# Merged query/key split buffer with paired stacking DMAs, and a later schedule for the value, head-transpose, divide, layer-norm and store steps

A Trainium2 kernel in raw Bass, reviewed for correctness before it was run.

## The reference

~~~python
import numpy as np
import jax
import jax.numpy as jnp
def _softmax(x, axis=-1):
    return jax.nn.softmax(x, axis=axis)
def _gelu(x):
    return jax.nn.gelu(x, approximate=True)
def _silu(x):
    return jax.nn.silu(x)
def _sigmoid(x):
    return jax.nn.sigmoid(x)
def _layernorm(x, axis=-1, eps=1e-05):
    m = jnp.mean(x, axis=axis, keepdims=True)
    v = jnp.var(x, axis=axis, keepdims=True)
    return (x - m) / jnp.sqrt(v + eps)
def _scatter_add(tgt, idx, src, axis=0):
    return tgt.at[idx].add(src)
def _segment_sum(src, seg, n):
    return jax.ops.segment_sum(src, seg, n)
kernel_name = 'mk_adj_resnorm_d1_adj_r2_406f9f'
def setup_inputs(seed: int=0):
    np.random.seed(seed)
    _w = jnp.asarray
    def _rec_inputs():
        import jax
        import jax.numpy as jnp
        _gk = jax.random.key(seed)
        x = -0.0001538 + 1 * jax.random.normal(jax.random.fold_in(_gk, 1), (32, 256, 384), jnp.float32)
        _a = jax.random.bernoulli(jax.random.fold_in(_gk, 2), 0.0078125, (32, 256, 256))
        _af = _a.astype(jnp.float32)
        _af = _af * jax.random.uniform(jax.random.fold_in(_gk, 3), (32, 256, 256), jnp.float32, 0.05, 0.999992)
        adj = _af
        return (x, adj)
    x, adj = _rec_inputs()
    def _L0_gnn_setup():
        import jax, jax.numpy as jnp
        import numpy as np
        B, N, D, H = (8, 512, 384, 12)
        HD = D // H
        def _split_heads(x):
            b, n, _ = x.shape
            return x.reshape(b, n, H, HD).transpose(0, 2, 1, 3)
        key = jax.random.key(seed)
        ks = jax.random.split(key, 10)
        input_graph = jax.random.normal(ks[0], (B, N, D), dtype=jnp.float32)
        u = jax.random.uniform(ks[1], (B, N, N), dtype=jnp.float32)
        keep = jax.random.uniform(ks[2], (B, N, N)) < 0.15
        adj = jnp.where(keep, u, 0.0)
        s = 1.0 / np.sqrt(D)
        Wq = jax.random.normal(ks[3], (D, D), dtype=jnp.float32) * s
        bq = jnp.zeros((D,), dtype=jnp.float32)
        Wk = jax.random.normal(ks[4], (D, D), dtype=jnp.float32) * s
        bk = jnp.zeros((D,), dtype=jnp.float32)
        Wv = jax.random.normal(ks[5], (D, D), dtype=jnp.float32) * s
        bv = jnp.zeros((D,), dtype=jnp.float32)
        beta = jnp.asarray(0.1, dtype=jnp.float32)
        return {'input_graph': input_graph, 'adj': adj, 'Wq': Wq, 'bq': bq, 'Wk': Wk, 'bk': bk, 'Wv': Wv, 'bv': bv, 'beta': beta}
    _L0_gnn_all = _L0_gnn_setup()
    _L0_gnn_in = {k: v for k, v in _L0_gnn_all.items() if k in ('Wq', 'bq', 'Wk', 'bk', 'Wv', 'bv', 'beta')}
    del _L0_gnn_all
    return {'x': x, 'adj': adj, 'L0_gnn_Wq': _L0_gnn_in['Wq'], 'L0_gnn_bq': _L0_gnn_in['bq'], 'L0_gnn_Wk': _L0_gnn_in['Wk'], 'L0_gnn_bk': _L0_gnn_in['bk'], 'L0_gnn_Wv': _L0_gnn_in['Wv'], 'L0_gnn_bv': _L0_gnn_in['bv'], 'L0_gnn_beta': _L0_gnn_in['beta']}
def reference(x, adj, L0_gnn_Wq, L0_gnn_bq, L0_gnn_Wk, L0_gnn_bk, L0_gnn_Wv, L0_gnn_bv, L0_gnn_beta):
    import jax
    import jax.numpy as jnp
    def _L0_gnn_ref(input_graph, adj, Wq, bq, Wk, bk, Wv, bv, beta):
        import jax, jax.numpy as jnp
        import numpy as np
        B, N, D, H = (8, 512, 384, 12)
        HD = D // H
        def _split_heads(x):
            b, n, _ = x.shape
            return x.reshape(b, n, H, HD).transpose(0, 2, 1, 3)
        q = _split_heads(input_graph @ Wq + bq)
        k = _split_heads(input_graph @ Wk + bk)
        v = _split_heads(input_graph @ Wv + bv)
        scores = jnp.einsum('bhqd,bhkd->bhqk', q, k) / jnp.sqrt(jnp.asarray(HD, input_graph.dtype))
        adj_e = adj[:, None, :, :]
        scores = scores + beta * adj_e
        scores = jnp.where(adj_e > 0, scores, jnp.asarray(-9000000000000000.0, scores.dtype))
        probs = jax.nn.softmax(scores, axis=-1)
        out = jnp.einsum('bhqk,bhkd->bhqd', probs, v)
        return out.transpose(0, 2, 1, 3).reshape(input_graph.shape[0], input_graph.shape[1], D)
    x = _layernorm(x + _L0_gnn_ref(x, adj, L0_gnn_Wq, L0_gnn_bq, L0_gnn_Wk, L0_gnn_bk, L0_gnn_Wv, L0_gnn_bv, L0_gnn_beta), axis=-1)
    return x
_drawn_inputs = setup_inputs
def setup_inputs(seed=0):
    import zlib
    import numpy as np
    out = dict(_drawn_inputs(seed))
    spreads = {'L0_gnn_bq': (0.0, 0.322), 'L0_gnn_bk': (0.0, 0.8), 'L0_gnn_bv': (0.0, 0.1)}
    factors = {}
    for name, (base, spread) in spreads.items():
        noise = np.random.default_rng([zlib.crc32(name.encode()), seed]).standard_normal(out[name].shape)
        drawn = base * np.exp(spread * noise) if base else spread * noise
        out[name] = jnp.asarray(drawn.astype(out[name].dtype))
    for name, factor in factors.items():
        out[name] = (out[name] * factor).astype(out[name].dtype)
    return out
~~~

## The kernel before

This version passed the check below.

~~~python
from contextlib import ExitStack
import concourse.bass as bass
from concourse import mybir
F32 = mybir.dt.float32
F32R = mybir.dt.float32r
I32 = mybir.dt.int32
ALU = mybir.AluOpType
ACT = mybir.ActivationFunctionType
P = 128
PARTS = 3
MASKED = -9.0e15
BIG = 3.0e38
EPS = 1e-5
RSQRT_SEED = 0x5F3759DF
NEWTON = 3
DMA = 16
def graph_attention_program(nc, x, adj, wq, bq, wk, bk, wv, bv, beta, out):
    B, N, D = x.shape
    HD = 32
    H = D // HD
    T = N // P
    C = D // P
    G = D // P
    J = P // HD
    STEPS = H
    NS = 3
    NT = 2
    NP = 8
    JOBS = 2 * G + T + C
    LOWS = 2 * G + C
    KV, KX = 2 * G, 2 * G + T
    EXPS = T * H
    PAIRS = B // 2
    x_v = x.rearrange("b (t p) d -> b p t d", p=P)
    adj_v = adj.rearrange("b (t p) k -> b p t k", p=P)
    out_v = out.rearrange("b (t p) d -> b p t d", p=P)
    ctx = ExitStack()
    with ctx:
        def sb(name, shape, dt=F32):
            return ctx.enter_context(nc.sbuf_tensor(name, shape, dt))
        def sem(name):
            return ctx.enter_context(nc.semaphore(name))
        w_raw = sb("w_raw", [P, 3, C, D])
        w_high = sb("w_high", [P, 3, C, D], F32R)
        w_low = sb("w_low", [P, 3, C, D], F32R)
        qk_bias = sb("qk_bias", [P, 2, G])
        bv_row = sb("bv_row", [P, D])
        beta_col = sb("beta_col", [P, 1])
        ident = sb("ident", [P, P])
        x_sb = sb("x_sb", [P, 2, T, D])
        adj_sb = sb("adj_sb", [P, 2, T, N])
        adj_beta = sb("adj_beta", [P, T, N])
        not_edge = sb("not_edge", [P, T, N])
        bias_sb = sb("bias_sb", [P, 2, T, N])
        x_res = sb("x_res", [P, 2, T, D])
        xt_high = sb("xt_high", [P, C, N], F32R)
        xt_low = sb("xt_low", [P, C, N], F32R)
        qk_high = sb("qk_high", [P, 2, G, N], F32R)
        qk_low = sb("qk_low", [P, 2, G, N], F32R)
        stack = sb("stack", [P, 2, 2, J, G, N], F32R)
        v_sb = sb("v_sb", [P, 2, T, D])
        neg_scores = sb("neg_scores", [P, 4, N])
        neg_max = sb("neg_max", [P, 2, T, H])
        probs = sb("probs", [P, 4, N])
        row_sum = sb("row_sum", [P, 2, T, H])
        inv_sum = sb("inv_sum", [P, 2, T, H])
        probs_t = sb("probs_t", [P, NP, T, N])
        heads_t = sb("heads_t", [P, N])
        att = sb("att", [P, 2, T, D])
        y_sb = sb("y_sb", [P, T, D])
        stats = sb("stats", [P, T, 6])
        mean_var = sb("mean_var", [P, T, 2])
        var_eps = sb("var_eps", [P, T])
        half_bits = sb("half_bits", [P, T], I32)
        rstd = sb("rstd", [P, T])
        nt_a = sb("nt_a", [P, T])
        nt_b = sb("nt_b", [P, T])
        nt_c = sb("nt_c", [P, T])
        shift = sb("shift", [P, T])
        o_sb = sb("o_sb", [P, 2, T, D])
        def bank(name):
            return ctx.enter_context(nc.psum_tensor(name, [P, 512], F32))
        s_bank = [bank(f"s_bank{n}") for n in range(NS)]
        t_bank = [bank(f"t_bank{n}") for n in range(NT)]
        o_bank = bank("o_bank")
        j_bank = [bank(f"j_bank{n}") for n in range(2)]
        w_in = sem("w_in")
        small_in = sem("small_in")
        x_in = [sem(f"x_in{n}") for n in range(2)]
        adj_in = [sem(f"adj_in{n}") for n in range(2)]
        stacked = [[sem(f"stacked_{q}{j}") for j in range(J)] for q in "qk"]
        out_done = [sem(f"out_done{n}") for n in range(2)]
        ident_zero = sem("ident_zero")
        ident_ready = sem("ident_ready")
        w_scaled = sem("w_scaled")
        w_high_ready = sem("w_high_ready")
        w_low_ready = sem("w_low_ready")
        scores_ready = sem("scores_ready")
        turned = sem("turned")
        group_ready = sem("group_ready")
        group_turned = sem("group_turned")
        job_ready = sem("job_ready")
        max_ready = sem("max_ready")
        probs_t_v = sem("probs_t_v")
        probs_t_a = sem("probs_t_a")
        low_ready = sem("low_ready")
        high_ready = sem("high_ready")
        exp_ready = sem("exp_ready")
        heads_t_ready = sem("heads_t_ready")
        inv_ready = sem("inv_ready")
        att_ready = sem("att_ready")
        not_edge_ready = sem("not_edge_ready")
        stats_ready = sem("stats_ready")
        moments_ready = sem("moments_ready")
        half_ready = sem("half_ready")
        adj_beta_ready = sem("adj_beta_ready")
        bias_ready = sem("bias_ready")
        res_ready = sem("res_ready")
        y_ready = sem("y_ready")
        var_ready = sem("var_ready")
        chain = sem("chain")
        normed = sem("normed")
        passed_v, passed_p, passed_s = sem("passed_v"), sem("passed_p"), sem("passed_s")
        CHAIN = 4 * NEWTON + 2
        def count(i, par, each, more):
            return i * (2 * each) + (par * each + more)
        def wait(eng, s, value):
            if not (isinstance(value, int) and value <= 0):
                eng.wait_ge(s, value)
        def take_wait(eng, s):
            eng.sem_inc(s, 1)
        def job_count(i, par, k):
            return count(i, par, JOBS, C + k + 1)
        def low_count(i, par, k):
            done = k + 1 if k < KV else KV if k < KX else k + 1 - T
            return count(i, par, LOWS, C + done)
        def walk(eng, batch):
            batch(0, 0)
            batch(0, 1)
            with eng.Fori(1, PAIRS - 1) as i:
                batch(i, 0)
                batch(i, 1)
            batch(PAIRS - 1, 0)
            batch(PAIRS - 1, 1)
        def is_last(i, par):
            return isinstance(i, int) and i == PAIRS - 1 and par == 1
        def is_tail(i):
            return isinstance(i, int) and i == PAIRS - 1
        def by_scalar(h):
            return h % J == 3
        def copied(n):
            if n < 0:
                v, a = copied(n + H)
                return v - copied(H)[0], a - copied(H)[1]
            a = sum(by_scalar(h) for h in range(n))
            return n - a, a
        def copy_slot_free(eng, i, par, h):
            done = (par * H + h - NP) // J + 1 - par * G
            wait(eng, group_ready, count(i, par, G, done))
        block = ctx.enter_context(nc.Block())
        @block.sync
        def _(sp):
            for n, w in enumerate((wq, wk, wv)):
                sp.dma_start(w_raw[:, n, :, :], w.rearrange("(c p) n -> p c n", p=P)).then_inc(w_in, DMA)
            def held(value):
                return value if isinstance(value, int) else sp.snap(value)
            def load_x(i, par):
                sp.dma_start(x_sb[:, par, :, :], x_v[2 * i + par]).then_inc(x_in[par], DMA)
            def load_adj(i, par):
                sp.dma_start(adj_sb[:, par, :, :], adj_v[2 * i + par]).then_inc(adj_in[par], DMA)
            load_x(0, 0)
            load_adj(0, 0)
            with nc.allow_non_contiguous_dma("a few small biases"):
                for n, b in enumerate((bq, bk)):
                    sp.dma_start(qk_bias[:, n, :], b.rearrange("(g p) -> p g", p=P)).then_inc(small_in, DMA)
                sp.dma_start(bv_row[:, :], bv.rearrange("(a d) -> a d", a=1).to_broadcast([P, D])).then_inc(small_in, DMA)
                sp.dma_start(beta_col[:, :], beta.to_broadcast([P, 1])).then_inc(small_in, DMA)
            load_x(0, 1)
            load_adj(0, 1)
            def stack_parts(i, par):
                lows = [held(low_count(i, par, G * q + G - 1)) for q in range(2)]
                multiplied = held(count(i, par, STEPS, -STEPS))
                for q in range(2):
                    wait(sp, low_ready, lows[q])
                    take_wait(sp, passed_s)
                    if q == 0:
                        wait(sp, scores_ready, multiplied)
                    for j in range(J):
                        rows = slice(HD * j, HD * (j + 1))
                        for part in range(PARTS):
                            src = qk_low if part == 2 - q else qk_high
                            sp.dma_start(stack[HD * part:HD * (part + 1), par, q, j, :, :].bitcast(F32),
                                         src[rows, q, :, :].bitcast(F32)).then_inc(stacked[q][j], DMA)
            def store(i, par):
                wait(sp, normed, count(i, par, T, T))
                sp.dma_start(out_v[2 * i + par], o_sb[:, par, :, :]).then_inc(out_done[par], DMA)
            stack_parts(0, 0)
            def batch(i, par):
                first = isinstance(i, int) and i == 0
                jobs, batches = held(job_count(i, par, -1)), held(count(i, par, 1, 1))
                if not first:
                    store(i - 1, par)
                if not is_tail(i):
                    wait(sp, job_ready, jobs)
                    take_wait(sp, passed_s)
                    wait(sp, res_ready, batches)
                    load_x(i + 1, par)
                    wait(sp, bias_ready, batches)
                    load_adj(i + 1, par)
                if not is_last(i, par):
                    stack_parts(i + par, 1 - par)
            walk(sp, batch)
            store(PAIRS - 1, 0)
            store(PAIRS - 1, 1)
            sp.wait_ge(out_done[0], DMA * PAIRS)
            sp.wait_ge(out_done[1], DMA * PAIRS)
        @block.tensor
        def _(pe):
            def turn_x(i, par, c, k, jobs_before):
                if c == 0:
                    wait(pe, x_in[par], (i + 1) * DMA)
                b = j_bank[k % 2]
                for t in range(T):
                    mm = pe.transpose(b[:, t * P:(t + 1) * P], x_sb[:, par, t, c * P:(c + 1) * P], ident[:, :])
                mm.then_inc(job_ready, 1)
            def free_bank(high, low):
                wait(pe, high_ready, high)
                wait(pe, low_ready, low)
            def project(i, par, k, ahead=True):
                b = j_bank[(C + par * JOBS + k) % 2]
                if k >= 2:
                    free_bank(job_count(i, par, k - 2), low_count(i, par, k - 2))
                else:
                    free_bank(count(i, par, JOBS, C + k - 1), count(i, par, LOWS, C + k - 1))
                if k == 0:
                    wait(pe, low_ready, count(i, par, LOWS, C))
                if k < KV:
                    q, g = k // G, k % G
                    pairs = [(wp[:, q, c, g * P:(g + 1) * P], xp[:, c, :])
                             for wp, xp in ((w_high, xt_high), (w_high, xt_low), (w_low, xt_high)) for c in range(C)]
                    n = N
                elif k < KX:
                    t = k - KV
                    pairs = [(xp[:, c, t * P:(t + 1) * P], wp[:, 2, c, :])
                             for wp, xp in ((w_high, xt_high), (w_high, xt_low), (w_low, xt_high)) for c in range(C)]
                    n = D
                else:
                    turn_x(i + par, 1 - par, k - KX, C + par * JOBS + k, None)
                    return
                for m, (w, a) in enumerate(pairs):
                    mm = pe.matmul(b[:, 0:n], w, a, start=(m == 0), stop=(m == len(pairs) - 1))
                mm.then_inc(job_ready, 1)
            def scores(i, par, h):
                g, j = h // J, h % J
                if g == 0:
                    for q in range(2):
                        wait(pe, stacked[q][j], count(i, par, PARTS * DMA, PARTS * DMA))
                wait(pe, max_ready, count(i, par, EXPS, T * (h - NS + 1)))
                b = s_bank[h % NS]
                R = PARTS * HD
                for t in range(T):
                    mm = pe.matmul(b[:, t * N:(t + 1) * N], stack[0:R, par, 0, j, g, t * P:(t + 1) * P],
                                   stack[0:R, par, 1, j, g, :], start=True, stop=True)
                mm.then_inc(scores_ready, 1)
            def turn(i, par, h):
                wait(pe, exp_ready, count(i, par, EXPS, T * (h + 1)))
                done_v, done_a = copied(h - NT + 1)
                wait(pe, probs_t_v, count(i, par, copied(H)[0], done_v))
                wait(pe, probs_t_a, count(i, par, copied(H)[1], done_a))
                b = t_bank[h % NT]
                for t in range(T):
                    for k in range(T):
                        mm = pe.transpose(b[:, k * N + t * P:k * N + (t + 1) * P],
                                          probs[:, (T * h + t) % 4, k * P:(k + 1) * P], ident[:, :])
                mm.then_inc(turned, 1)
            def values(i, par, g):
                wait(pe, probs_t_v, count(i, par, copied(H)[0], copied(J * (g + 1))[0]))
                wait(pe, probs_t_a, count(i, par, copied(H)[1], copied(J * (g + 1))[1]))
                if g == 0:
                    wait(pe, high_ready, job_count(i, par, KX - 1))
                wait(pe, att_ready, count(i, par, G, g))
                for k in range(T):
                    for j in range(J):
                        h = J * g + j
                        mm = pe.matmul(o_bank[HD * j:HD * (j + 1), 0:N], v_sb[:, par, k, h * HD:(h + 1) * HD],
                                       probs_t[:, (par * H + h) % NP, k, :], start=(k == 0), stop=(k == T - 1))
                mm.then_inc(group_ready, 1)
            def turn_group(i, par, g):
                wait(pe, heads_t_ready, count(i, par, G, g + 1))
                for t in range(T):
                    mm = pe.transpose(o_bank[:, N + t * P:N + (t + 1) * P], heads_t[:, t * P:(t + 1) * P], ident[:, :])
                mm.then_inc(group_turned, 1)
            pe.wait_ge(ident_ready, 1)
            for c in range(C):
                if c >= 2:
                    free_bank(c - 1, c - 1)
                turn_x(0, 0, c, c, None)
            pe.wait_ge(w_low_ready, 1)
            for k in range(JOBS):
                project(0, 0, k)
            scores(0, 0, 0)
            scores(0, 0, 1)
            def batch(i, par):
                for h in range(H):
                    if h + 2 < H:
                        scores(i, par, h + 2)
                    elif not is_last(i, par):
                        scores(i + par, 1 - par, h + 2 - H)
                    turn(i, par, h)
                    if h % J == 1:
                        if h > J:
                            values(i, par, h // J - 1)
                        elif not (isinstance(i, int) and i == 0 and par == 0):
                            values(i - 1 + par, 1 - par, G - 1)
                    if h % J == 3:
                        if h > J:
                            turn_group(i, par, h // J - 1)
                        elif not (isinstance(i, int) and i == 0 and par == 0):
                            turn_group(i - 1 + par, 1 - par, G - 1)
                    if h < JOBS and not is_last(i, par):
                        if h < KX or not is_tail(i):
                            project(i + par, 1 - par, h)
            walk(pe, batch)
            values(PAIRS - 1, 1, G - 1)
            turn_group(PAIRS - 1, 1, G - 1)
        @block.scalar
        def _(act):
            def exps(i, par, h):
                for t in range(T):
                    wait(act, max_ready, count(i, par, EXPS, T * h + t + 1))
                    if t == 0:
                        wait(act, turned, count(i, par, STEPS, h - 1))
                    slot = (T * h + t) % 4
                    nc.scalar.activation(probs[:, slot, :], neg_scores[:, slot, :], ACT.Exp,
                                         bias=neg_max[:, par, t, h:h + 1], scale=-1.0,
                                         accum_out=row_sum[:, par, t, h:h + 1]).then_inc(exp_ready, 1)
            def high(i, par, k):
                wait(act, job_ready, job_count(i, par, k))
                b = j_bank[(C + par * JOBS + k) % 2]
                if k < KV:
                    q, g = k // G, k % G
                    if g == 0:
                        for j in range(J):
                            wait(act, stacked[q][j], count(i, par, PARTS * DMA, 0))
                    ins = nc.scalar.activation(qk_high[:, q, g, :], b[:, 0:N], ACT.Identity, bias=qk_bias[:, q, g:g + 1])
                elif k < KX:
                    t = k - KV
                    wait(act, group_ready, count(i, par, G, -G))
                    ins = nc.scalar.activation(v_sb[:, par, t, :], b[:, 0:D], ACT.Identity)
                else:
                    ins = nc.scalar.activation(xt_high[:, k - KX, :], b[:, 0:N], ACT.Identity)
                ins.then_inc(high_ready, 1)
            def copy_turned(i, par, h):
                wait(act, turned, count(i, par, STEPS, h + 1))
                copy_slot_free(act, i, par, h)
                nc.scalar.activation(probs_t[:, (par * H + h) % NP, :, :], t_bank[h % NT][:, :].rearrange(
                    "p (k q) -> p k q", k=T), ACT.Identity).then_inc(probs_t_a, 1)
            def copy_group(i, par, g):
                wait(act, group_ready, count(i, par, G, g + 1))
                wait(act, group_turned, count(i, par, G, g))
                nc.scalar.activation(heads_t[:, :], o_bank[:, 0:N], ACT.Identity).then_inc(heads_t_ready, 1)
            for c in range(C):
                act.wait_ge(job_ready, c + 1)
                nc.scalar.activation(xt_high[:, c, :], j_bank[c % 2][:, 0:N], ACT.Identity).then_inc(high_ready, 1)
            act.wait_ge(w_scaled, 2)
            for k in range(JOBS):
                high(0, 0, k)
            exps(0, 0, 0)
            def batch(i, par):
                start = isinstance(i, int) and i == 0 and par == 0
                for h in range(H):
                    if h + 1 < H:
                        exps(i, par, h + 1)
                    elif not is_last(i, par):
                        exps(i + par, 1 - par, 0)
                    if h >= 1 and by_scalar(h - 1):
                        copy_turned(i, par, h - 1)
                    if h == 0 and by_scalar(H - 1) and not start:
                        copy_turned(i - 1 + par, 1 - par, H - 1)
                    if h % J == 2:
                        if h > J:
                            copy_group(i, par, h // J - 1)
                        elif not start:
                            copy_group(i - 1 + par, 1 - par, G - 1)
                    if 1 <= h <= JOBS and not is_last(i, par):
                        if h - 1 < KX or not is_tail(i):
                            high(i + par, 1 - par, h - 1)
            walk(act, batch)
            copy_turned(PAIRS - 1, 1, H - 1)
            copy_group(PAIRS - 1, 1, G - 1)
        @block.vector
        def _(dve):
            def maxima(i, par, h):
                wait(dve, scores_ready, count(i, par, STEPS, h + 1))
                if h == 0:
                    wait(dve, bias_ready, count(i, par, 1, 1))
                for t in range(T):
                    wait(dve, exp_ready, count(i, par, EXPS, T * (h - 2) + t + 1))
                    take_wait(dve, passed_v)
                    nc.vector.tensor_tensor_reduce(
                        neg_scores[:, (T * h + t) % 4, :], s_bank[h % NS][:, t * N:(t + 1) * N], bias_sb[:, par, t, :],
                        -1.0, BIG, ALU.add, ALU.min, neg_max[:, par, t, h:h + 1]).then_inc(max_ready, 1)
            def low(i, par, k):
                wait(dve, high_ready, job_count(i, par, k))
                b = j_bank[(C + par * JOBS + k) % 2]
                if k < KV:
                    q, g = k // G, k % G
                    ins = nc.vector.scalar_tensor_tensor(qk_low[:, q, g, :], b[:, 0:N], qk_bias[:, q, g:g + 1],
                                                         qk_high[:, q, g, :].bitcast(F32), ALU.add, ALU.subtract)
                else:
                    ins = nc.vector.tensor_tensor(xt_low[:, k - KX, :], b[:, 0:N],
                                                  xt_high[:, k - KX, :].bitcast(F32), ALU.subtract)
                ins.then_inc(low_ready, 1)
            def copy_turned(i, par, h):
                wait(dve, turned, count(i, par, STEPS, h + 1))
                copy_slot_free(dve, i, par, h)
                nc.vector.tensor_copy(probs_t[:, (par * H + h) % NP, :, :], t_bank[h % NT][:, :].rearrange(
                    "p (k q) -> p k q", k=T)).then_inc(probs_t_v, 1)
            def invert(i, par, g):
                wait(dve, exp_ready, count(i, par, EXPS, T * J * (g + 1)))
                nc.vector.reciprocal(inv_sum[:, par, :, J * g:J * (g + 1)],
                                     row_sum[:, par, :, J * g:J * (g + 1)]).then_inc(inv_ready, 1)
            def divide(i, par, g):
                wait(dve, group_turned, count(i, par, G, g + 1))
                wait(dve, inv_ready, count(i, par, G, g + 1))
                if g == 0:
                    wait(dve, y_ready, count(i, par, 1, -1))
                nc.vector.tensor_tensor(
                    att[:, par, :, g * P:(g + 1) * P].rearrange("p t (j d) -> p t j d", j=J),
                    o_bank[:, N:2 * N].rearrange("p (t j d) -> p t j d", t=T, j=J),
                    inv_sum[:, par, :, J * g:J * (g + 1)].unsqueeze(3).to_broadcast([P, T, J, HD]),
                    ALU.mult).then_inc(att_ready, 1)
            def edges(i, par):
                wait(dve, adj_in[par], (i + 1) * DMA)
                wait(dve, bias_ready, count(i, par, 1, 0))
                nc.vector.tensor_scalar(not_edge[:, :, :], adj_sb[:, par, :, :], 0.0, MASKED,
                                        ALU.is_le, ALU.mult).then_inc(not_edge_ready, 1)
            def moments(i, par, t):
                if t == 0:
                    wait(dve, y_ready, count(i, par, 1, 1))
                nc.vector.bn_stats(stats[:, t, :], y_sb[:, t, :]).then_inc(stats_ready, 1)
            def gather_moments(i, par):
                wait(dve, normed, count(i, par, T, 0))
                for t in range(T):
                    dve.wait_ge(stats_ready, count(i, par, T, t + 1))
                    take_wait(dve, passed_v)
                    nc.vector.bn_aggr(mean_var[:, t, :], stats[:, t, :]).then_inc(moments_ready, 1)
            def seed(i, par):
                dve.wait_ge(var_ready, count(i, par, 1, 1))
                nc.vector.tensor_scalar(half_bits[:, :], var_eps[:, :].bitcast(I32), 1, None,
                                        ALU.logical_shift_right).then_inc(half_ready, 1)
            dve.wait_ge(w_in, 3 * DMA)
            dve.wait_ge(small_in, 4 * DMA)
            scale = float(HD) ** -0.5
            nc.vector.tensor_scalar(w_raw[:, 0, :, :], w_raw[:, 0, :, :], scale, None, ALU.mult).then_inc(w_scaled, 1)
            nc.vector.tensor_scalar(qk_bias[:, 0, :], qk_bias[:, 0, :], scale, None, ALU.mult).then_inc(w_scaled, 1)
            dve.wait_ge(w_scaled, 2)
            nc.vector.tensor_copy(w_high[:, :, :, :], w_raw[:, :, :, :]).then_inc(w_high_ready, 1)
            for c in range(C):
                dve.wait_ge(high_ready, c + 1)
                nc.vector.tensor_tensor(xt_low[:, c, :], j_bank[c % 2][:, 0:N], xt_high[:, c, :].bitcast(F32),
                                        ALU.subtract).then_inc(low_ready, 1)
            dve.wait_ge(w_high_ready, 1)
            nc.vector.tensor_tensor(w_low[:, :, :, :], w_raw[:, :, :, :], w_high[:, :, :, :].bitcast(F32),
                                    ALU.subtract).then_inc(w_low_ready, 1)
            edges(0, 0)
            for k in range(JOBS):
                if not KV <= k < KX:
                    low(0, 0, k)
            maxima(0, 0, 0)
            maxima(0, 0, 1)
            def batch(i, par):
                start = isinstance(i, int) and i == 0 and par == 0
                before, other = i - 1 + par, 1 - par
                for h in range(H):
                    if h + 2 < H:
                        maxima(i, par, h + 2)
                    elif not is_last(i, par):
                        maxima(i + par, other, h + 2 - H)
                    if not by_scalar(h):
                        copy_turned(i, par, h)
                    if 1 <= h <= JOBS and not is_last(i, par):
                        k = h - 1
                        if k < KV or (k >= KX and not is_tail(i)):
                            low(i + par, other, k)
                    if h == 1 and not is_last(i, par):
                        edges(i + par, other)
                    if h % J == 3:
                        if h > J:
                            invert(i, par, h // J - 1)
                        elif not start:
                            invert(before, other, G - 1)
                    if h == 0 and not start:
                        divide(before, other, G - 2)
                    if h == J and not start:
                        divide(before, other, G - 1)
                    if h > J and h % J == 0:
                        divide(i, par, h // J - 2)
                    if h in (J + 2, J + 3) and not start:
                        moments(before, other, h - J - 2)
                    if h == J + 4 and not start:
                        gather_moments(before, other)
                    if h == J + 6 and not start:
                        seed(before, other)
            walk(dve, batch)
            divide(PAIRS - 1, 1, G - 2)
            invert(PAIRS - 1, 1, G - 1)
            divide(PAIRS - 1, 1, G - 1)
            for t in range(T):
                moments(PAIRS - 1, 1, t)
            gather_moments(PAIRS - 1, 1)
            seed(PAIRS - 1, 1)
        @block.gpsimd
        def _(pool):
            nc.gpsimd.memset(ident[:, :], 0.0).then_inc(ident_zero, 1)
            pool.wait_ge(ident_zero, 1)
            nc.gpsimd.affine_select(out=ident[:, :], in_=ident[:, :], compare_op=ALU.not_equal, fill=1.0, base=0,
                                    pattern=[[-1, P]], channel_multiplier=1).then_inc(ident_ready, 1)
            pool.wait_ge(small_in, 4 * DMA)
            def bias(i, par):
                wait(pool, adj_in[par], (i + 1) * DMA)
                wait(pool, bias_ready, count(i, par, 1, 0))
                take_wait(pool, passed_p)
                nc.gpsimd.tensor_scalar(adj_beta[:, :, :], adj_sb[:, par, :, :], 0.0, beta_col[:, 0:1],
                                        ALU.max, ALU.mult).then_inc(adj_beta_ready, 1)
                pool.wait_ge(adj_beta_ready, count(i, par, 1, 1))
                pool.wait_ge(not_edge_ready, count(i, par, 1, 1))
                wait(pool, max_ready, count(i, par, EXPS, -EXPS))
                nc.gpsimd.tensor_tensor(bias_sb[:, par, :, :], adj_beta[:, :, :], not_edge[:, :, :],
                                        ALU.add).then_inc(bias_ready, 1)
            def residual(i, par):
                wait(pool, x_in[par], (i + 1) * DMA)
                wait(pool, y_ready, count(i, par, 1, -1))
                nc.gpsimd.tensor_tensor(x_res[:, par, :, :], x_sb[:, par, :, :],
                                        bv_row[:, :].unsqueeze(1).to_broadcast([P, T, D]), ALU.add).then_inc(res_ready, 1)
            def add_residual(i, par):
                wait(pool, att_ready, count(i, par, G, G))
                pool.wait_ge(res_ready, count(i, par, 1, 1))
                wait(pool, normed, count(i, par, T, 0))
                nc.gpsimd.tensor_tensor(y_sb[:, :, :], att[:, par, :, :], x_res[:, par, :, :], ALU.add).then_inc(y_ready, 1)
            def layer_norm(i, par):
                step = [0]
                def link(ins):
                    step[0] += 1
                    ins.then_inc(chain, 1)
                    pool.wait_ge(chain, count(i, par, CHAIN, step[0]))
                    take_wait(pool, passed_p)
                wait(pool, moments_ready, count(i, par, T, T))
                take_wait(pool, passed_p)
                nc.gpsimd.tensor_scalar(var_eps[:, :], mean_var[:, :, 1], 1.0, EPS, ALU.mult, ALU.add).then_inc(var_ready, 1)
                pool.wait_ge(var_ready, count(i, par, 1, 1))
                pool.wait_ge(half_ready, count(i, par, 1, 1))
                take_wait(pool, passed_p)
                link(nc.gpsimd.tensor_scalar(rstd[:, :].bitcast(I32), half_bits[:, :], -1.0, float(RSQRT_SEED),
                                             ALU.mult, ALU.add))
                for _ in range(NEWTON):
                    link(nc.gpsimd.tensor_tensor(nt_a[:, :], rstd[:, :], rstd[:, :], ALU.mult))
                    link(nc.gpsimd.tensor_tensor(nt_b[:, :], nt_a[:, :], var_eps[:, :], ALU.mult))
                    link(nc.gpsimd.tensor_scalar(nt_c[:, :], nt_b[:, :], -0.5, 1.5, ALU.mult, ALU.add))
                    link(nc.gpsimd.tensor_tensor(rstd[:, :], rstd[:, :], nt_c[:, :], ALU.mult))
                link(nc.gpsimd.tensor_tensor(shift[:, :], mean_var[:, :, 0], rstd[:, :], ALU.mult))
                assert step[0] == CHAIN
                wait(pool, out_done[par], i * DMA)
                take_wait(pool, passed_p)
                for t in range(T):
                    nc.gpsimd.tensor_scalar(o_sb[:, par, t, :], y_sb[:, t, :], rstd[:, t:t + 1], shift[:, t:t + 1],
                                            ALU.mult, ALU.subtract).then_inc(normed, 1)
            bias(0, 0)
            residual(0, 0)
            def batch(i, par):
                start = isinstance(i, int) and i == 0 and par == 0
                if not is_last(i, par):
                    bias(i + par, 1 - par)
                if not start:
                    add_residual(i - 1 + par, 1 - par)
                if not is_last(i, par):
                    residual(i + par, 1 - par)
                if not start:
                    layer_norm(i - 1 + par, 1 - par)
            walk(pool, batch)
            add_residual(PAIRS - 1, 1)
            layer_norm(PAIRS - 1, 1)
_INS = ["x", "adj", "L0_gnn_Wq", "L0_gnn_bq", "L0_gnn_Wk", "L0_gnn_bk", "L0_gnn_Wv", "L0_gnn_bv", "L0_gnn_beta"]
def kernel(**inputs):
    import numpy as _np
    import concourse.bacc as _bacc
    from concourse import mybir as _mybir
    from concourse.bass_utils import run_bass_kernel_spmd as _run
    nc = _bacc.Bacc("TRN2", target_bir_lowering=False, num_devices=1)
    arrays, args = {}, []
    for name in _INS:
        a = _np.ascontiguousarray(inputs[name])
        if a.ndim == 0 or name.endswith("beta"):
            a = a.reshape(1, 1)
        arrays[f"in_{name}_dram"] = a
        args.append(nc.dram_tensor(f"in_{name}_dram", a.shape, _mybir.dt.from_np(a.dtype), kind="ExternalInput").ap())
    shape = inputs["x"].shape
    args.append(nc.dram_tensor("out_0_dram", shape, _mybir.dt.float32, kind="ExternalOutput").ap())
    graph_attention_program(nc, *args)
    r = _run(nc, [arrays], core_ids=[0])
    return r.results[0]["out_0_dram"]
~~~

## The change

The high and low halves of Q and K move into one buffer, `qk_parts`, so that a single strided DMA fills the query and key side of a stack block. Each batch then issues 12 stacking DMAs instead of 24, tracked by four semaphores instead of eight. The group steps (values, copy, transpose, divide) and the layer-norm steps run a little later, so each engine waits less on its predecessor. The output store moves behind the next batch's loads and stacking, so it no longer holds them up.

~~~diff
--- before.py
+++ after.py
@@ -6,9 +6,10 @@
 I32 = mybir.dt.int32
 ALU = mybir.AluOpType
 ACT = mybir.ActivationFunctionType
 P = 128
-PARTS = 3
+PAIRED = ((0, 0), (0, 1), (1, 0))
+PARTS = len(PAIRED)
 MASKED = -9.0e15
 BIG = 3.0e38
 EPS = 1e-5
 RSQRT_SEED = 0x5F3759DF
@@ -54,10 +55,9 @@
         bias_sb = sb("bias_sb", [P, 2, T, N])
         x_res = sb("x_res", [P, 2, T, D])
         xt_high = sb("xt_high", [P, C, N], F32R)
         xt_low = sb("xt_low", [P, C, N], F32R)
-        qk_high = sb("qk_high", [P, 2, G, N], F32R)
-        qk_low = sb("qk_low", [P, 2, G, N], F32R)
+        qk_parts = sb("qk_parts", [P, 4, G, N], F32R)
         stack = sb("stack", [P, 2, 2, J, G, N], F32R)
         v_sb = sb("v_sb", [P, 2, T, D])
         neg_scores = sb("neg_scores", [P, 4, N])
         neg_max = sb("neg_max", [P, 2, T, H])
@@ -87,9 +87,9 @@
         w_in = sem("w_in")
         small_in = sem("small_in")
         x_in = [sem(f"x_in{n}") for n in range(2)]
         adj_in = [sem(f"adj_in{n}") for n in range(2)]
-        stacked = [[sem(f"stacked_{q}{j}") for j in range(J)] for q in "qk"]
+        stacked = [sem(f"stacked{j}") for j in range(J)]
         out_done = [sem(f"out_done{n}") for n in range(2)]
         ident_zero = sem("ident_zero")
         ident_ready = sem("ident_ready")
         w_scaled = sem("w_scaled")
@@ -177,30 +177,24 @@
                 sp.dma_start(beta_col[:, :], beta.to_broadcast([P, 1])).then_inc(small_in, DMA)
             load_x(0, 1)
             load_adj(0, 1)
             def stack_parts(i, par):
-                lows = [held(low_count(i, par, G * q + G - 1)) for q in range(2)]
                 multiplied = held(count(i, par, STEPS, -STEPS))
-                for q in range(2):
-                    wait(sp, low_ready, lows[q])
-                    take_wait(sp, passed_s)
-                    if q == 0:
-                        wait(sp, scores_ready, multiplied)
-                    for j in range(J):
-                        rows = slice(HD * j, HD * (j + 1))
-                        for part in range(PARTS):
-                            src = qk_low if part == 2 - q else qk_high
-                            sp.dma_start(stack[HD * part:HD * (part + 1), par, q, j, :, :].bitcast(F32),
-                                         src[rows, q, :, :].bitcast(F32)).then_inc(stacked[q][j], DMA)
+                wait(sp, low_ready, low_count(i, par, KV - 1))
+                take_wait(sp, passed_s)
+                wait(sp, scores_ready, multiplied)
+                for j in range(J):
+                    for n, (q_part, k_part) in enumerate(PAIRED):
+                        src = qk_parts[HD * j:HD * (j + 1), q_part:2 + k_part + 1:2 + k_part - q_part, :, :]
+                        sp.dma_start(stack[HD * n:HD * (n + 1), par, :, j, :, :].bitcast(F32),
+                                     src.bitcast(F32)).then_inc(stacked[j], DMA)
             def store(i, par):
                 wait(sp, normed, count(i, par, T, T))
                 sp.dma_start(out_v[2 * i + par], o_sb[:, par, :, :]).then_inc(out_done[par], DMA)
             stack_parts(0, 0)
             def batch(i, par):
                 first = isinstance(i, int) and i == 0
                 jobs, batches = held(job_count(i, par, -1)), held(count(i, par, 1, 1))
-                if not first:
-                    store(i - 1, par)
                 if not is_tail(i):
                     wait(sp, job_ready, jobs)
                     take_wait(sp, passed_s)
                     wait(sp, res_ready, batches)
@@ -208,8 +202,10 @@
                     wait(sp, bias_ready, batches)
                     load_adj(i + 1, par)
                 if not is_last(i, par):
                     stack_parts(i + par, 1 - par)
+                if not first:
+                    store(i - 1, par)
             walk(sp, batch)
             store(PAIRS - 1, 0)
             store(PAIRS - 1, 1)
             sp.wait_ge(out_done[0], DMA * PAIRS)
@@ -252,10 +248,9 @@
                 mm.then_inc(job_ready, 1)
             def scores(i, par, h):
                 g, j = h // J, h % J
                 if g == 0:
-                    for q in range(2):
-                        wait(pe, stacked[q][j], count(i, par, PARTS * DMA, PARTS * DMA))
+                    wait(pe, stacked[j], count(i, par, PARTS * DMA, PARTS * DMA))
                 wait(pe, max_ready, count(i, par, EXPS, T * (h - NS + 1)))
                 b = s_bank[h % NS]
                 R = PARTS * HD
                 for t in range(T):
@@ -306,22 +301,23 @@
                         scores(i, par, h + 2)
                     elif not is_last(i, par):
                         scores(i + par, 1 - par, h + 2 - H)
                     turn(i, par, h)
-                    if h % J == 1:
+                    if h % J == 2:
                         if h > J:
                             values(i, par, h // J - 1)
                         elif not (isinstance(i, int) and i == 0 and par == 0):
                             values(i - 1 + par, 1 - par, G - 1)
-                    if h % J == 3:
+                    if h % J == 0 and not (isinstance(i, int) and i == 0 and par == 0 and h <= J):
                         if h > J:
-                            turn_group(i, par, h // J - 1)
-                        elif not (isinstance(i, int) and i == 0 and par == 0):
-                            turn_group(i - 1 + par, 1 - par, G - 1)
+                            turn_group(i, par, h // J - 2)
+                        else:
+                            turn_group(i - 1 + par, 1 - par, G - 2 + h // J)
                     if h < JOBS and not is_last(i, par):
                         if h < KX or not is_tail(i):
                             project(i + par, 1 - par, h)
             walk(pe, batch)
+            turn_group(PAIRS - 1, 1, G - 2)
             values(PAIRS - 1, 1, G - 1)
             turn_group(PAIRS - 1, 1, G - 1)
         @block.scalar
         def _(act):
@@ -338,12 +334,12 @@
                 wait(act, job_ready, job_count(i, par, k))
                 b = j_bank[(C + par * JOBS + k) % 2]
                 if k < KV:
                     q, g = k // G, k % G
-                    if g == 0:
+                    if k == 0:
                         for j in range(J):
-                            wait(act, stacked[q][j], count(i, par, PARTS * DMA, 0))
-                    ins = nc.scalar.activation(qk_high[:, q, g, :], b[:, 0:N], ACT.Identity, bias=qk_bias[:, q, g:g + 1])
+                            wait(act, stacked[j], count(i, par, PARTS * DMA, 0))
+                    ins = nc.scalar.activation(qk_parts[:, 2 * q, g, :], b[:, 0:N], ACT.Identity, bias=qk_bias[:, q, g:g + 1])
                 elif k < KX:
                     t = k - KV
                     wait(act, group_ready, count(i, par, G, -G))
                     ins = nc.scalar.activation(v_sb[:, par, t, :], b[:, 0:D], ACT.Identity)
@@ -376,9 +372,9 @@
                     if h >= 1 and by_scalar(h - 1):
                         copy_turned(i, par, h - 1)
                     if h == 0 and by_scalar(H - 1) and not start:
                         copy_turned(i - 1 + par, 1 - par, H - 1)
-                    if h % J == 2:
+                    if h % J == 3:
                         if h > J:
                             copy_group(i, par, h // J - 1)
                         elif not start:
                             copy_group(i - 1 + par, 1 - par, G - 1)
@@ -404,10 +400,10 @@
                 wait(dve, high_ready, job_count(i, par, k))
                 b = j_bank[(C + par * JOBS + k) % 2]
                 if k < KV:
                     q, g = k // G, k % G
-                    ins = nc.vector.scalar_tensor_tensor(qk_low[:, q, g, :], b[:, 0:N], qk_bias[:, q, g:g + 1],
-                                                         qk_high[:, q, g, :].bitcast(F32), ALU.add, ALU.subtract)
+                    ins = nc.vector.scalar_tensor_tensor(qk_parts[:, 2 * q + 1, g, :], b[:, 0:N], qk_bias[:, q, g:g + 1],
+                                                         qk_parts[:, 2 * q, g, :].bitcast(F32), ALU.add, ALU.subtract)
                 else:
                     ins = nc.vector.tensor_tensor(xt_low[:, k - KX, :], b[:, 0:N],
                                                   xt_high[:, k - KX, :].bitcast(F32), ALU.subtract)
                 ins.then_inc(low_ready, 1)
@@ -489,19 +485,19 @@
                         if h > J:
                             invert(i, par, h // J - 1)
                         elif not start:
                             invert(before, other, G - 1)
-                    if h == 0 and not start:
+                    if h == 1 and not start:
                         divide(before, other, G - 2)
-                    if h == J and not start:
+                    if h == J + 1 and not start:
                         divide(before, other, G - 1)
-                    if h > J and h % J == 0:
+                    if h > J + 1 and h % J == 1:
                         divide(i, par, h // J - 2)
-                    if h in (J + 2, J + 3) and not start:
-                        moments(before, other, h - J - 2)
-                    if h == J + 4 and not start:
+                    if h in (J + 3, J + 4) and not start:
+                        moments(before, other, h - J - 3)
+                    if h == J + 5 and not start:
                         gather_moments(before, other)
-                    if h == J + 6 and not start:
+                    if h == J + 7 and not start:
                         seed(before, other)
             walk(dve, batch)
             divide(PAIRS - 1, 1, G - 2)
             invert(PAIRS - 1, 1, G - 1)
~~~

## The check

The check is the build for the chip, then a run in the instruction-level simulator with its race detector on. The run must end, and the outputs must be finite and agree with the reference within bounds. The ways it can end:

A. it passes
B. a data race: two accesses to the same memory (SBUF, PSUM or DRAM) that nothing orders, a PSUM bank conflict among them
C. a semaphore race: a wait that different increments can meet, or an increment or clear that is not ordered with a wait and can change what the wait sees
D. deadlock or hang: instructions wait on each other for ever, whether the build finds the cycle, the simulator stops, or the run times out
E. NaN or inf turns up in an output or on the way
F. wrong values: finite, but they differ from the reference by more than the check allows
G. a read of memory that was never written or still holds another tile's data, or an access out of bounds
H. the build refuses the kernel: no space, an operand or instruction that the hardware rules do not allow, or a check of the builder such as low-precision accumulation
I. the chip stops the program with an error

## The review, before the run

Sizes: T=2, G=3, J=4, H=12, JOBS=11, LOWS=9, KV=6, KX=8, 32 batches. Below, n = 2i+par.

**Paired slices.** `qk_parts` holds q-high, q-low, k-high, k-low at 0 to 3. The three slices are `0:3:2`, `0:4:3` and `1:3:1`, giving {0,2}, {0,3} and {1,2}. These are the old Q = high, high, low and K = high, low, high. Source and destination are both [32, 2, 3, 256] with rows of 768 contiguous floats. The stop never exceeds 4. The remaining build risk is that stepped slices whose span is not a multiple of the step must count by rounding up.

**`stacked[j]`.** Three DMAs × 16 = 48 per batch match `PARTS * DMA` in both waits. Batch n+1's DMAs need its `low_ready`. That needs `high`, whose k == 0 step waits for all four semaphores at 48(n+1). No later increment can meet an earlier wait.

**`qk_parts` reuse.** The wait at k == 0 covers Q and K together. It must, since every DMA now reads both sides. DVE's low writes follow through `high_ready`. SP waits for `low_count(i, par, KV - 1)` = 9n+9, so all six highs and lows have landed.

**`stack` reuse.** `scores_ready` ≥ 12n−12 means batch n−2 has been fully read. Destinations for different j interleave in the free dimension but share no bytes. The earlier version already had interleaved strided accesses: `invert` reads `row_sum` while ACT writes later heads. It passed, so exact strides appear to be tracked.

**`o_bank` and `heads_t`.** Per batch:
- PE: h=0 turn(n−1,1), h=2 values(n−1,2), h=4 turn(n−1,2), h=6 values(n,0), h=8 turn(n,0), h=10 values(n,1).
- ACT copies: h=3, 7, 11.
- DVE divides: h=1, 5, 9.

The chain is values → `group_ready` → copy → `heads_t_ready` → turn → `group_turned` → divide → `att_ready` → next values. It is fully serial, so there is no PSUM collision. After the walk, PE adds `turn_group(PAIRS - 1, 1, G - 2)`. The DVE tail already divides that group, and ACT copied it at h=11. Start guards skip h=0 and h=4 on PE and h=1 and h=5 on DVE.

**Deadlock, the place deserving least trust.**
- values(n,0) at PE h=6 needs the divide at DVE h=5, which needs PE h=4.
- values(n−1,2) at PE h=2 needs DVE h=1, which needs PE h=0 and h=1.
- ACT h=7 needs PE h=6; PE h=8 needs ACT h=7; DVE h=9 needs PE h=8; PE h=10 needs DVE h=9; ACT h=11 needs PE h=10.
- The `probs_t` ring: heads 4–7 need values(n−1,2) from PE h=2; heads 8–11 need values(n,0) from PE h=6. Both come before the copies. The guard counts `group_ready`, so it is schedule-independent.
- Every edge points backward.

**Layer norm.** Moments are at h=7 and 8, gather at 9, seed at 11, all below H=12. Pool reaches `add_residual(n-1)` after DVE h=5, and `bias(n+1)` needs only edges from h=1. Pool then starts `bias(n+2)` in batch n+1, ahead of its use at DVE h=10.

**Store moved.** `layer_norm(n-1)` needs store(n−3), at the end of SP batch n−1. That batch's stacking needs lows from DVE batch n−1, h=6. store(n−3) needs norms from Pool batch n−2. There is no cycle. The x and adj reloads have their own `job_ready`, `res_ready` and `bias_ready` waits, so they never relied on `normed`. Successive stores of one parity stay serialized through `out_done`.

**Other buffers.** `v_sb` waits for `group_ready` ≥ 3(n−1) when batch n is written. `att` waits for `y_ready`. `stats`, `mean_var` and `half_bits` keep their ordering through `y_ready`, `normed` and `var_ready`. SBUF total is unchanged. The un-held `low_ready` value is computed before its wait, as in `store`.

**Numerics.** The same products and dtypes are used; results should match the old version.

A 0.89, B 0.03, C 0.01, D 0.03, E 0.003, F 0.01, G 0.004, H 0.02, I 0.003
Forecast: A.

## The result

The version passed the check.

## Why

With n = 2i+par, the change rests on four places. The single pass shows that the version as a whole meets this check. Each slip below was not run and is read from the code.

**One buffer, read by every stacking DMA.** ACT writes slots 0 and 2 of `qk_parts`, DVE writes 1 and 3, and SP reads them in pairs. Each DMA now touches both sides, so the old wait per side would not fit. The new one is taken at `if k == 0:` over all four semaphores: `wait(act, stacked[j], count(i, par, PARTS * DMA, 0))`. For batch n that is 48n, so all earlier stacking has landed before the first overwrite. DVE follows through `high_ready`. SP waits for `low_count(i, par, KV - 1)`, or 9n+9, so all six highs and six lows exist before the first DMA is issued. With that wait left at the Q lows, the DMAs could read K slots that are not yet written.

**Counts and slices.** Each `stacked[j]` gets three DMAs of 16 per batch, 48, and both waits use `PARTS * DMA`. Leaving the old count of two semaphores on one, 96 per batch, would hang the scores. The slices `0:3:2`, `0:4:3` and `1:3:1` pick {0,2}, {0,3} and {1,2}: high·high, high·low and low·high, as before. Two of them reach two elements only if the count rounds up. The build accepted them against a destination with two sides. A wrong pairing could lose a correction term, which would show only in the values.

**The later group schedule.** Per batch, PE turns groups at h = 0, 4, 8 and multiplies values at 2, 6, 10; ACT copies at 3, 7, 11; DVE divides at 1, 5, 9. `o_bank` is handed along one chain: `group_ready`, `heads_t_ready`, `group_turned`, `att_ready`. No two engines hold the bank at once. Each wait points to an earlier step: values at PE h=6 need the divide at DVE h=5, which needs the turn at PE h=4. The copies by ACT are earlier too: head 11 of the previous batch at h=0, before PE h=2.

The edges of the walk are where a slip would bite:
- PE's guard ends in `h <= J`. Without `h <= J` alone, the first batch would also skip `turn_group(0, 0, 0)` at h=8. Without the whole guard, it would issue `turn_group(-1, 1, 1)` at h=0. Its wait value is −1, so the wait is skipped and PE reads `heads_t` before any write.
- DVE's `h > J + 1` keeps h=5 out. With `h > J`, h=5 would also call `divide(i, par, -1)`.
- After the walk, DVE's `divide(PAIRS - 1, 1, G - 2)` needs `group_turned` at 95. PE supplies it with the added `turn_group(PAIRS - 1, 1, G - 2)`, which stands before the last `values`. Without that line both engines would wait for ever.

**The store behind the stacking.** In SP batch n the store of batch n−2 now follows the stacking for n+1. Pool's `wait(pool, out_done[par], i * DMA)` in `layer_norm(n-1)` needs store(n−3), at the end of SP batch n−1. That lies behind lows from DVE batch n−1, h=6, and norms from Pool batch n−2. Both are earlier, so no cycle closes. The reloads of x and adj keep their own waits.

**What stays open.** No run with a part left out is shown, so it is not settled which guard is needed and which is slack. The destinations of different j interleave without sharing bytes. The pass fits a detector that follows exact strides, but nothing above states how it compares them. Whether the new schedule is faster is not shown.

## On a chip

The stacking relies on three DMAs in flight on one semaphore. The Trainium skill, "DMA: Bandwidth & Descriptors", says that intermediate values do not tell which bytes have landed; the code waits only for batch totals, and the next batch's DMAs on a semaphore are issued only after its `high` step at k == 0 has seen the total, so this should hold on a chip, though no chip run is shown. Nothing above shows the chip's values or timing for the new schedule.

## The review in hindsight

The forecast was right. The step that decided it was counting each moved step against its producer, including the guards at the start and the added `turn_group(PAIRS - 1, 1, G - 2)` at the end, and then following the moved store through `out_done` to "There is no cycle."

It also closed the `qk_parts` reuse by noting that the wait at k == 0 must cover Q and K together, since every DMA now reads both sides.

Three small gaps remain. "Every edge points backward" was stated without the ACT copies on which `values` also waits, heads 11, 3 and 7 at ACT h = 0, 4 and 8; these are backward too, so the claim stands. The rounding of the stepped slices was left as a build risk, and the code alone does not settle it; the pass does. The remark that `bias(n+1)` "needs only edges from h=1" leaves out its waits on `adj_in` and on `max_ready` at 24n, which are met by earlier steps too.

## What to carry to other kernels

When two buffers are merged so that one transfer reads both, widen the wait that frees the buffer to every reader, widen the wait before the transfer to every writer, and recount increments per semaphore. When steps are moved within a pipelined loop, list each step's new trip per engine and check that every wait points to an earlier one. Then check the first trip's guards and the code after the loop, where a shifted step must be skipped or added by hand.
